# A change to a kernel

A Trainium2 kernel in Tile. Each change is traced through the code before it is run; then its result is given, and at the end why.

## The inputs

The reference program's inputs, by name, type and shape:

~~~text
x: float32 [6250, 256]
src: int32 [200000]
dst: int32 [200000]
L0_gnn_W: float32 [256, 256]
L0_gnn_b: float32 [256]
L0_mix_Wqkv: float32 [768, 256]
L0_mix_ln1_g: float32 [256]
L0_mix_ln1_b: float32 [256]
L0_mix_W1: float32 [256, 256]
L0_mix_b1: float32 [256]
L0_mix_W2: float32 [256, 256]
L0_mix_b2: float32 [256]
L0_mix_ln2_g: float32 [256]
L0_mix_ln2_b: float32 [256]
L0_ffn_gate_w: float32 [256, 8]
L0_ffn_gate_b: float32 [8]
L0_ffn_w1: float32 [8, 256, 1024]
L0_ffn_b1: float32 [8, 1024]
L0_ffn_w2: float32 [8, 1024, 256]
L0_ffn_b2: float32 [8, 256]
~~~

## The kernel

This version passes the check below. Parts that the changes do not touch are left out, as marked.

~~~python
from contextlib import ExitStack
import concourse.bass as bass
import concourse.tile as tile
from concourse import mybir
from concourse._compat import with_exitstack
# ... lines 6 to 12 stand in the diff
PSUM = bass.MemoryType.PSUM
DRAM = bass.MemoryType.DRAM
P = 128
N_NODES = 6250
N_EDGES = 200000
D = 256
NB = 49
TAIL = N_NODES - (NB - 1) * P
# ... lines 21 to 24 left out
LP, LR = 125, 25
LN = 8
SN, ST = 112, 7
# ... lines 28 to 30 left out
ND = (NB + 1) // 2
NDC = ND // 5
GN = 6
NG = 22
HID = NB * GN // 2
NGB = NB // 2
# ... lines 37 to 47 stand in the diff
CAP = 977
# ... lines 49 to 54 stand in the diff
    ctx: ExitStack,
    tc: tile.TileContext,
    x, src, dst, gnn_w, gnn_b, wqkv_t, ln1_g, ln1_b, w1_t, b1_c, w2_t, b2, ln2_g, ln2_b,
    gate_w, gate_b, fw1, fb1_c, fw2, fb2, out,
):
    nc = tc.nc
    V = nc.vector
    def rows(t):
        return P if t < NB - 1 else TAIL
    def node_rows(ap, t0, n):
        r = rows(t0)
        return ap[t0 * P:t0 * P + n * r, :].rearrange("(t p) d -> p t d", p=r)
    fours = [(t, 4) for t in range(0, NB - 1, 4)] + [(NB - 1, 1)]
    twos = [(t, 2) for t in range(0, NB - 1, 2)] + [(NB - 1, 1)]
    const = ctx.enter_context(tc.tile_pool(name="const", bufs=1))
    keep = ctx.enter_context(tc.tile_pool(name="keep", bufs=1))
    dram = ctx.enter_context(tc.tile_pool(name="dram", bufs=1, space=DRAM))
    def iota(pool, shape, name, pattern, base=0, mult=0, dtype=F32):
        o = pool.tile(shape, dtype, name=name)
# ... lines 74 to 97 stand in the diff
    kps = early.enter_context(tc.tile_pool(name="kvps", bufs=1, space=PSUM))
    LE = LR * SE
# ... lines 100 to 112 stand in the diff
    for f in fours[2:]:
        load_x(*f)
    nx = raw.tile([LP, 1], I32, name="nx")
# ... lines 116 to 124 stand in the diff
    V.memset(ones, 1.0)
    pid = iota(const, [P, NB], "pid", [[P, NB]], mult=1)
    valid = const.tile([P, NB], F32, name="valid")
    V.tensor_scalar(valid, pid, float(N_NODES) - 0.5, None, op0=OP.is_lt)
    iota8 = iota(const, [P, N_EXP], "iota8", [[1, N_EXP]])
    iota8p = const.tile([P, N_EXP], F32, name="iota8p")
    V.tensor_scalar(iota8p, iota8, float(N_EXP), None, op0=OP.add)
    rowb = iota(const, [P, P], "rowb", [[1, P]], dtype=BF16)
    hib = iota(const, [P, NB * GN], "hib", [[1, NB * GN]], base=-HID, dtype=BF16)
    nz = SLOTS // P
    blank = raw.tile([P, nz, 2], F32, name="blank")
    V.memset(blank[:, :, 0:1], 0.0)
# ... lines 137 to 143 stand in the diff
    kvb = keep.tile([P, 2, 132], F32, name="kvb")
    base = keep.tile([P, N_EXP], F32, name="base")
    V.memset(base, 0.0)
    mstat = keep.tile([P, 6, 2], F32, name="mstat")
    V.memset(mstat, 1.0)
    def rsqrt(pool, o, v, add, name, bufs=1):
        r, w = v.shape
        def t(k):
            return pool.tile([P, w], F32, name=f"rs_{k}{name}", tag=f"rs_{k}{name}", bufs=bufs)[:r]
        h, s, y = t("h"), t("s"), t("y")
        V.tensor_scalar(h, v, add, -0.5, op0=OP.add, op1=OP.mult)
        V.tensor_scalar(y.bitcast(I32), h.bitcast(I32), -0.5, float(0x5F3759DF - 2 ** 22 - 2 ** 30),
                        op0=OP.mult, op1=OP.add)
        for k in range(3):
            V.tensor_mul(s, y, y)
            V.tensor_mul(s, s, h)
            V.scalar_tensor_tensor(o if k == 2 else y, s, 1.5, y, op0=OP.add, op1=OP.mult)
    def bank():
        return mps.tile([P, 512], F32, name="mm", tag="mm")
    def pair(tag, bufs, name):
        return mx.tile([P, 2, D], F32, name=name, tag=tag, bufs=bufs)
# ... lines 165 to 170 left out
    oneb = raw.tile([P, 1], BF16, name="oneb")
# ... lines 172 to 176 left out
    V.tensor_scalar(p16i, p16i, 15, None, op0=OP.bitwise_and)
    p16 = raw.tile([P, 1], F32, name="p16")
    V.tensor_scalar(p16, p16i, float(LN), None, op0=OP.mult)
    off16 = iota(raw, [P, P], "off16", [[1, P]])
    V.tensor_scalar(off16, off16, p16, None, op0=OP.subtract)
    grp = iota(raw, [P, ST], "grp", [[-16, ST]], mult=1)
    grp2 = raw.tile([P, ST], F32, name="grp2")
    V.tensor_scalar(grp2, grp, 0.0, None, op0=OP.is_ge)
    V.scalar_tensor_tensor(grp, grp, 15.5, grp2, op0=OP.is_lt, op1=OP.mult)
    nxt = raw.tile([P, P], F32, name="nxt")
    V.tensor_scalar(nxt, jp, -1.0, None, op0=OP.is_equal)
    wrap = raw.tile([P, P], F32, name="wrap")
    V.tensor_scalar(wrap, jp, float(P - 1), None, op0=OP.is_equal)
    sel0 = raw.tile([P, P], F32, name="sel0")
    V.tensor_scalar(sel0, ones, pid[:, 0:1], None, op0=OP.mult)
# ... lines 192 to 197 stand in the diff
    goff = raw.tile([P, NGC], F32, name="goff")
    V.scalar_tensor_tensor(goff, nth, -float(EB), rid, op0=OP.mult, op1=OP.add)
    V.tensor_scalar(goff, goff, float(EB), float(P), op0=OP.add, op1=OP.mult)
    nfirst = raw.tile([P, NGC], F32, name="nfirst")
    V.tensor_scalar(nfirst, nth, 2.0 * P, -float(P), op0=OP.mult, op1=OP.add)
    gov = raw.tile([P, NGC], F32, name="gov")
    V.tensor_scalar(gov, rid, float(NGT) - 0.5, None, op0=OP.is_lt)
    pg = iota(raw, [P, NG], "pg", [[GN, NG]])
    V.tensor_scalar(pg[:, NG - 1:], pg[:, NG - 1:], -2.0, None, op0=OP.add)
    selg = raw.tile([P, NG], F32, name="selg")
    V.tensor_scalar(selg, pg, pid[:, 0:1], None, op0=OP.is_equal)
# ... lines 209 to 212 left out
    W = 5 * NG
    size = raw.tile([P, 1], F32, name="size")
    V.tensor_scalar(size, pid[:, 0:1], float(GN * (NG - 2)) - 0.5, -2.0, op0=OP.is_gt, op1=OP.mult)
    V.tensor_scalar(size, size, float(GN), None, op0=OP.add)
    hmask = raw.tile([P, 4, 32], F32, name="hmask")
    nc.gpsimd.iota(hmask, pattern=[[-32, 4], [0, 32]], base=0, channel_multiplier=1,
                   allow_small_or_imprecise_dtypes=True)
    hm2 = raw.tile([P, 4, 32], F32, name="hm2")
    V.tensor_scalar(hm2, hmask, 0.0, None, op0=OP.is_ge)
    V.scalar_tensor_tensor(hmask, hmask, 31.0, hm2, op0=OP.is_le, op1=OP.mult)
    vas = []
    for i in range(2):
        va = raw.tile([P, 2, 129], F32, name=f"va{i}")
# ... lines 226 to 232 stand in the diff
        nc.sync.dma_start(w, bass.AP(tensor=ap.tensor, offset=ap.offset, ap=[[0, P], [1, n]]))
        return w
    def columns(ap, name):
# ... lines 236 to 254 left out
    cr_ps = rps.tile([P, 512], F32, name="cr_ps")
    sm_ps = rps.tile([P, 512], F32, name="sm_ps")
    one_by_one = (dst.rearrange("(n o) -> n o", o=1), src.rearrange("(n o) -> n o", o=1))
    begin = raw.tile([P, NB + 1], F32, name="begin")
    V.memset(begin[:, NB:], float(N_EDGES))
# ... lines 260 to 264 left out
    def by_eights():
        for t0 in range(0, NB, 8):
            t1 = min(NB, t0 + 8)
# ... lines 268 to 274 stand in the diff
            V.scalar_tensor_tensor(nmr[:, t0:t1], mv[:, t0:t1, 0], -1.0, rstd[:, t0:t1], op0=OP.mult, op1=OP.mult)
            normed_to[0] = t1
            yield
    stats = by_eights()
    def row_weights():
        w = raw.tile([P, NB], F32, name="w", tag="w")
        V.tensor_mul(w, rstd, dinv)
# ... lines 282 to 322 stand in the diff
        V.tensor_copy(at0i, at0)
        ers = []
        def window(k):
            er = rw.tile([SN, SW], I32, name="er", tag="er", bufs=4)
            nc.gpsimd.indirect_dma_start(
                out=er, out_offset=None, in_=one_by_one[0],
                in_offset=bass.IndirectOffsetOnAxis(ap=at0i[:, k:k + 1], axis=0))
            ers.append(er)
        for k in range(4):
            window(k)
        yield from x_stats(24)
# ... lines 334 to 352 left out
        V.tensor_tensor(cnt, cnt, at0.unsqueeze(1).to_broadcast([SN, LN, ST]), op=OP.add)
        mask = raw.tile([SN, LN * ST, ST], F32, name="mask")
        V.tensor_tensor(mask, cnt.rearrange("p i k -> p (i k)").unsqueeze(2).to_broadcast([SN, LN * ST, ST]),
                        grp[:SN].unsqueeze(1).to_broadcast([SN, LN * ST, ST]), op=OP.mult)
        be_ps = cr_ps[:, 64:64 + NB]
        for i in range(LN):
            pick = rw.tile([P, P], F32, name="pick", tag="pick", bufs=1)
            V.tensor_scalar(pick, off16, float(i), None, op0=OP.is_equal)
            nc.tensor.matmul(be_ps, pick[:SN], mask[:, i * ST:(i + 1) * ST, :].rearrange("p k c -> p (k c)"),
                             start=(i == 0), stop=(i == LN - 1))
        yield
        V.tensor_copy(begin[:, :NB], be_ps)
        nx_ps = sm_ps[:, :NB]
# ... lines 366 to 372 stand in the diff
    def edge_lists():
        fb_ps = sm_ps[:, 64:64 + NGB]
        nc.tensor.matmul(fb_ps, sel0, begin[:, 1:2 * NGB:2], start=True, stop=True)
# ... lines 376 to 379 left out
        V.tensor_tensor(fd[:, 1:], fb[:, 1:], fb[:, :NGB - 1], op=OP.subtract)
        V.tensor_tensor(past, past, fd.unsqueeze(1).to_broadcast([P, NGC, NGB]), op=OP.mult)
        gst = raw.tile([P, NGC], F32, name="gst")
        V.tensor_reduce(gst, past, AX.X, OP.add)
# ... lines 384 to 402 left out
        def fetch(tiles, r, at):
            for w, a in zip(tiles, one_by_one):
                nc.gpsimd.indirect_dma_start(out=w[:r], out_offset=None, in_=a,
                                             in_offset=bass.IndirectOffsetOnAxis(ap=at, axis=0))
# ... lines 407 to 421 left out
        for c in range(NGC):
            if c % 4 == 0:
                et = [rps.tile([P, 512], F32, name="et_ps", tag="et_ps", bufs=2) for _ in range(2)]
            gd, gs = got.pop(c)
            gf, gf2 = gd.bitcast(F32), gs.bitcast(F32)
            V.tensor_scalar(gf, gd, nfirst[:, c:c + 1], None, op0=OP.subtract)
            V.tensor_copy(gf2, gs)
            yield
            for e, w in zip(et, (gf, gf2)):
                nc.tensor.transpose(e[:, c % 4 * P:(c % 4 + 1) * P], w, ident)
# ... lines 432 to 439 stand in the diff
            hs = rw.tile([P, 2 * P], I32, name="hs", tag="hs")
            kf = wd.bitcast(F32)
            V.tensor_scalar(kf[:W], wd[:W], node0[:W, c:c + 1], None, op0=OP.subtract)
            vl = rw.tile([P, 2 * P], F32, name="vl", tag="vl", bufs=1)
            V.tensor_scalar(vl[:W], kf[:W], 0.0, None, op0=OP.is_ge)
            V.scalar_tensor_tensor(vl[:W], kf[:W], gsize[:W], vl[:W], op0=OP.is_lt, op1=OP.mult)
            V.tensor_copy(vend[:W, c:c + 1], vl[:W, 2 * P - 1:])
            yield
            V.tensor_scalar(hs[:W], ws[:W], 7, None, op0=OP.arith_shift_right)
            V.tensor_scalar(ws[:W], ws[:W], P - 1, None, op0=OP.bitwise_and)
            V.scalar_tensor_tensor(kf[:W], hs[:W], float(GN), kf[:W], op0=OP.mult, op1=OP.add)
            yield
            V.scalar_tensor_tensor(kf[:W], kf[:W], -float(HID + 200), vl[:W], op0=OP.add, op1=OP.mult)
            V.tensor_scalar(kf[:W], kf[:W], 200.0, None, op0=OP.add)
            lf = hs.bitcast(F32)
            V.tensor_copy(lf[:W], ws[:W])
            yield
            for v, o in ((kf, hiT), (lf, loT)):
# ... lines 458 to 464 stand in the diff
    def checked():
        hl = LE // 2
        for i, w in ((0, hl), (1, hl - 1)):
            sh = rw.tile([LP, hl], BF16, name="sh", tag="sh", bufs=1)
            V.tensor_tensor(sh[:, :w], dl[:, i * hl:i * hl + w], dl[:, i * hl + 1:i * hl + w + 1], op=OP.is_gt)
            if w < hl:
                V.tensor_tensor(sh[:, w:], dl[:, LE - 1:], nx, op=OP.is_gt)
            V.tensor_reduce(odd[:LP, 5 * i:5 * i + 1], sh, AX.X, OP.add)
            yield
        V.tensor_reduce(odd[:W, 1:2], found["vend"][:W], AX.X, OP.add)
        V.tensor_reduce(odd[:SN, 2:3], found["full"], AX.X, OP.add)
        V.tensor_reduce(odd[:, 3:4], gov, AX.X, OP.add)
        wide = raw.tile([1, NGB], F32, name="wide")
# ... lines 478 to 483 stand in the diff
        yield from x_stats(NB)
# ... lines 485 to 492 stand in the diff
        if live:
            yield from lists
        V.tensor_add(lb_s, lb_s, b2_s)
        yield from checked()
    def blanks(t, n):
        r = min(P, SLOTS - t * P)
        slots = xbuf[t * P:t * P + n * r, :].rearrange("(t p) d -> p t d", p=r)
        for c in range(2):
            nc.sync.dma_start(slots[:, :, c * D:(c + 1) * D], zeros[:r].unsqueeze(1).to_broadcast([r, n, D]))
        nc.sync.dma_start(slots[:, :, 2 * D:], blank[:r, :n, :])
    def first_passes():
        NGR = len(twos)
        xts, xnts = {}, {}
        late = []
# ... lines 507 to 528 stand in the diff
                nc.tensor.matmul(kv_ps[:, g, :129], ek[:r, g * P:(g + 1) * P], va[:r, g, :],
                                 start=(t == 0 and g == 0), stop=(t == NB - 1 and g == 1))
        turned(0, normed(0))
        yield
        for gi in range(NGR):
            t0, n = twos[gi]
            r = rows(t0)
            nn = n * r
            load(gi + 3)
            xnt = xnts.pop(gi)
# ... lines 539 to 547 left out
            xn = normed(gi + 1) if gi + 1 < NGR else None
# ... lines 549 to 574 left out
    with tc.manual_schedule():
# ... lines 576 to 579 left out
        while any(live):
# ... lines 581 to 583 left out
            while live[0] and (f < FIRST * c or not live[1]):
                live[0] = next(F, "end") != "end"
                f += 1
# ... lines 587 to 593 stand in the diff
        badi = raw.tile([1, 1], I32, name="badi")
        V.tensor_scalar(badi, bad, 0.5, None, op0=OP.is_gt)
    rwx.close()
    flag = nc.values_load(badi[0:1, 0:1], min_val=0, max_val=1)
    with tc.If(flag == 1):
        with tc.tile_pool(name="gp", bufs=1, side="right") as gp:
            def gbank(name, w=P):
                return rps.tile([P, 512], F32, name=name, tag="et_ps", bufs=2)[:, :w]
            di = gp.tile([P, NC, P], I32, name="di")
            si = gp.tile([P, NC, P], I32, name="si")
# ... lines 604 to 625 left out
            def merged(i):
# ... lines 627 to 632 left out
                eq = gp.tile([P, P], F32, name="eq", tag="eq")
# ... lines 634 to 646 left out
            for c in range(NC):
                turned(c)
                with tc.For_i(0, P, 1) as i:
                    eq, toi = merged(i)
                    ct = gp.tile([P, 1], F32, name="ct", tag="ct")
                    V.tensor_reduce(ct, eq, AX.X, OP.add)
                    nc.gpsimd.indirect_dma_start(
                        out=deg_dram, out_offset=bass.IndirectOffsetOnAxis(ap=toi, axis=0),
                        in_=ct, in_offset=None, compute_op=OP.add)
            dg2 = gp.tile([P, AGR // P], F32, name="dg2")
# ... lines 657 to 683 stand in the diff
    with tc.tile_pool(name="ga", bufs=GB, side="right") as ga, \
            tc.tile_pool(name="de", bufs=2, side="right") as de, \
# ... lines 686 to 691 stand in the diff
        scatters = []
        def put_sum(t, ps):
# ... lines 694 to 774 stand in the diff
            t0 = twos[batch[0]][0]
            fullm = [P, m, N_EXP]
            def per_token(ap):
                return ap.unsqueeze(2).to_broadcast(fullm)
            def a3(name):
                return small([P, 4, N_EXP], name)[:, :m, :]
            def a2(name):
                return small([P, 4], name)[:, :m]
# ... lines 783 to 801 left out
            oh = a3("ohr")
# ... lines 803 to 810 left out
            pp = bank()
# ... lines 812 to 833 left out
            for b, (gi, i) in enumerate(tiles):
                r = rows(twos[gi][0])
                ins = nc.gpsimd.indirect_dma_start(
                    out=xbuf, out_offset=bass.IndirectOffsetOnAxis(ap=put[:r, b:b + 1], axis=0),
                    in_=slots[gi][:r, i, :], in_offset=None, bounds_check=SLOTS - 1, oob_is_err=False)
                tc.declare_no_dep(ins.ins, group="tokens", reason="each token has a slot of its own")
                tc.add_to_no_dep_group("tokens", ins.ins)
                yield
        def rounds():
            NGR = len(twos)
            xts, qs, ss, slots = {}, {}, {}, {}
            lgt = None
            def load(gi):
# ... lines 847 to 853 stand in the diff
            def of(gi):
                t0, n = twos[gi]
                return t0, n, rows(t0)
            def stats(s, r, n, at):
                for i in range(n):
                    six = small([P, 6], "six")
                    V.bn_stats(six[:r], s[:r, i, :])
                    V.bn_aggr(mstat[:r, at + i, :], six[:r])
            load(0)
            yield
            for k in range(-2, NGR):
                a = k + 2 if k + 2 < NGR else None
                b = k + 1 if 0 <= k + 1 < NGR else None
                c = k if k >= 0 else None
                while c is not None and any(twos[c][0] + i not in there for i in range(twos[c][1])):
# ... lines 869 to 877 stand in the diff
                if c is not None:
# ... lines 879 to 885 stand in the diff
                    q = qs[a]
                    ap_ = bank()[:, :264].rearrange("p (g w) -> p g w", g=2)
                    for g in range(2):
                        nc.tensor.matmul(ap_[:ar, g, :], q[:, g, i * ar:(i + 1) * ar], kvb[:, g, :],
                                         start=True, stop=True)
                    return ap_
                def attended(i, ap_):
# ... lines 893 to 904 stand in the diff
                if c is not None:
                    hp = bank().rearrange("p (c m) -> p c m", c=2)
                    for i in range(cn):
                        for h in range(2):
                            nc.tensor.matmul(hp[:cr, i, :], agt[:, h, i * cr:i * cr + cr], gnn_w_s[:, h, :],
                                             start=(h == 0), stop=(h == 1))
                if a is not None:
                    attended(0, ap0)
                    if an > 1:
                        ap1 = attend(1)
                yield
# ... lines 916 to 922 stand in the diff
                                               gnn_b_s[:cr], op0=OP.mult, op1=OP.add)
                yield
                if a is not None:
                    stats(ss[a], ar, an, 0)
                yield
                if c is not None:
                    V.scalar_tensor_tensor(slot[:cr, :cn, D:2 * D], ag[:cr, :cn, :], 0.0, xts.pop(c)[:cr, :cn, :],
# ... lines 930 to 939 stand in the diff
                def norm(o, s, r, n, at):
                    for i in range(n):
                        nc.scalar.activation(o[:r, i, :], s[:r, i, :], AF.Identity, bias=nb[:r, at + i:at + i + 1],
                                             scale=rs[:r, at + i:at + i + 1])
                if a is not None:
                    norm(ss[a], ss[a], ar, an, 0)
                if c is not None:
                    norm(slot[:, :, :D], slot[:, :, D:2 * D], cr, cn, 4)
                yield
                yield
# ... lines 950 to 956 stand in the diff
                    V.tensor_mul(s[:ar, :an, :], s[:ar, :an, :],
                                 ln1_g_s[:ar].unsqueeze(1).to_broadcast([ar, an, D]))
                if b is not None:
                    bt0, bn, br = of(b)
                    norm(ss[b], ss[b], br, bn, 2)
# ... lines 962 to 968 stand in the diff
                yield
                if a is not None:
                    hp = bank().rearrange("p (c m) -> p c m", c=2)
                    for g in range(2):
# ... lines 973 to 979 stand in the diff
                    V.tensor_mul(ss[b][:br, :bn, :], ss[b][:br, :bn, :],
                                 ln2_g_s[:br].unsqueeze(1).to_broadcast([br, bn, D]))
                yield
                if c is not None:
                    lp = bank()
                    for i in range(cn):
                        for h in range(2):
                            nc.tensor.matmul(lp[:cr, i * N_EXP:(i + 1) * N_EXP], xmt[:, h, i * cr:i * cr + cr],
                                             gate_s[:, h, :], start=(h == 0), stop=(h == 1))
                    if lgt is None:
# ... lines 990 to 992 left out
                    at = 2 * len(batch)
# ... lines 994 to 1016 left out
        G, Dn, S = gather(), dense(), rounds()
# ... lines 1018 to 1037 left out
    with tc.tile_pool(name="fw", bufs=2) as fw, tc.tile_pool(name="fc", bufs=1) as fc, \
            tc.tile_pool(name="fps", bufs=2, space=PSUM) as fps:
# ... lines 1040 to 1077 left out
        def group(e, have, i0, i1):
            w1e, w2e, xe, who, xets = have
            xet, at = xets[i0 // 4], i0 % 4 * P
            tiles = [(i, size_of(i)) for i in range(i0, i1)]
# ... lines 1082 to 1090 left out
            for j in range(0, len(tiles), 2):
                pair = tiles[j:j + 2]
# ... lines 1093 to 1100 left out
                parts = [(slice(0, len(pair)), P)] if pair[-1][1] == P else [(slice(0, 1), P), (slice(1, 2), last)]
# ... lines 1102 to 1119 left out
        for e in range(N_EXP):
            group(e, have, 0, 4)
            coming = prepare(e + 1) if e + 1 < N_EXP else None
# ... lines 1123 to 1131 left out
def kernel(**inputs):
# ... lines 1133 to 1152 left out
    for name in _INS:
        a = _np.ascontiguousarray(arrays[name])
        sent[f"in_{name}"] = a
        args.append(nc.dram_tensor(f"in_{name}", a.shape, mybir.dt.from_np(a.dtype), kind="ExternalInput").ap())
    args.append(nc.dram_tensor("out_0", (N_NODES, D), F32, kind="ExternalOutput").ap())
# ... lines 1158 to 1161 left out
~~~

## The check

Each version is built for the chip and then run in the instruction-level simulator with its race detector on. The run must end, and the outputs must be finite and agree with the reference within bounds. A version can fail by a data race, a semaphore race, a deadlock, NaN or inf, wrong values, a read of memory that it has not written, or a refusal by the build. The simulator fills memory that was never written with NaN and refuses most reads of bytes that still belong to an earlier tile. Tile gives a tile its slot at its first write; tiles of one tag take their slots in the order in which the code first writes them, while other ready work may be reordered; a deadlock over slots is found when the kernel is built.

## Change 1, to the kernel above

~~~diff
--- before.py
+++ after.py
@@ -6,7 +6,8 @@
 F32 = mybir.dt.float32
 BF16 = mybir.dt.bfloat16
 I32 = mybir.dt.int32
-U16 = mybir.dt.uint16
+U8 = mybir.dt.uint8
+FR = mybir.dt.float32r
 AF = mybir.ActivationFunctionType
 OP = mybir.AluOpType
 AX = mybir.AxisListType
@@ -37,11 +38,12 @@
 EB = 34
 NGT = NGB * EB
 NGC = (NGT + P - 1) // P
-GB = 13
-LAG = 11
+GB = 9
+LAG = 7
+AHEAD = 4
 SIDE = 0.74
 NX = 6
-FIRST = 0.92
+FIRST = 0.79
 ROW = 2 * D + 2
 N_EXP = 8
 DFF = 1024
@@ -49,6 +51,7 @@
 SLOTS = N_EXP * CAP
 NCT = (CAP + P - 1) // P
 EPS = 1e-5
+MOST = 250
 FAR = 1.0e6
 @with_exitstack
 def graph_block_kernel(
@@ -74,24 +77,40 @@
         nc.gpsimd.iota(o, pattern=pattern, base=base, channel_multiplier=mult,
                        allow_small_or_imprecise_dtypes=True)
         return o
-    g_dram = dram.tile([N_NODES, D], F32, name="g_dram")
+    g_dram = dram.tile([N_NODES, 2 * D], F32, name="g_dram")
     agg = dram.tile([AGR, D], F32, name="agg")
     deg_dram = dram.tile([AGR, 1], F32, name="deg_dram")
+    idx_dram = dram.tile([P, NGC * P], I32, name="idx_dram")
     q_dram = dram.tile([len(twos), P, 2, 2 * P], F32, name="q_dram")
     xbuf = dram.tile([SLOTS, ROW], F32, name="xbuf")
     main = ExitStack()
     lists = main.enter_context(tc.tile_pool(name="lists", bufs=1))
-    idx = lists.tile([P, NGC * P], I32, name="idx")
-    rel = lists.tile([P, NGC * P], F32, name="rel")
-    hiT = lists.tile([P, NDC, 2, 5 * NG], F32, name="hiT")
-    loT = lists.tile([P, NDC, 2, 5 * NG], F32, name="loT")
+    rel = lists.tile([P, NGC * P], BF16, name="rel")
+    hiT = lists.tile([P, NDC, 5 * NG, 2], BF16, name="hiT")
+    loT = lists.tile([P, NDC, 5 * NG, 2], BF16, name="loT")
     big = main.enter_context(tc.tile_pool(name="big", bufs=1))
-    tab = big.tile([P, NB, D], F32, name="tab")
+    tabs = {}
+    def table(t):
+        k = t // 8
+        if k not in tabs:
+            where = (3, 4, 5, 0, 1, 2, 6)[k]
+            tabs[k] = big.tile([P, min(8, NB - 8 * k), 2 * D], FR, name="tab", tag=f"T{where}")
+            if k == NB // 8:
+                V.memset(tabs[k], 0.0)
+        return tabs[k], t - 8 * k
+    def rows_of(t0, n):
+        o, at = table(t0)
+        return o[:rows(t0), at:at + n, :]
+    def source(t):
+        o, at = table(t)
+        return o[:, at, :]
+    xs_in = [big.tile([P, 16, D], F32, name="x_in", tag=f"T{k}") for k in range(3)]
     wpool = main.enter_context(tc.tile_pool(name="wts", bufs=1))
     mx = main.enter_context(tc.tile_pool(name="mx", bufs=1))
     mps = main.enter_context(tc.tile_pool(name="mmps", bufs=3, space=PSUM))
     early = ExitStack()
     raw = early.enter_context(tc.tile_pool(name="raw", bufs=1, side="right"))
+    x_last = raw.tile([P, 1, D], F32, name="x_last")
     rwx = ExitStack()
     rw = rwx.enter_context(tc.tile_pool(name="raww", bufs=2, side="right"))
     rps = early.enter_context(tc.tile_pool(name="rawps", bufs=1, space=PSUM))
@@ -100,13 +119,16 @@
     dl = raw.tile([LP, LE], I32, name="dl")
     for p0, p1 in ((0, 32), (32, 64), (64, 96), (96, LP)):
         nc.sync.dma_start(dl[p0:p1], dst[p0 * LE:p1 * LE].rearrange("(p e) -> p e", e=LE))
-    V.memset(tab[:, NB - 1, :], 0.0)
+    V.memset(x_last, 0.0)
     def load_w(ap, o, name, pool=wpool):
         w = pool.tile([P, 2, o], F32, name=name)
         nc.sync.dma_start(w, ap.rearrange("(c p) o -> p c o", p=P))
         return w
+    def x_in(t0, n):
+        r = rows(t0)
+        return x_last[:r] if t0 == NB - 1 else xs_in[t0 // 16][:r, t0 % 16:t0 % 16 + n, :]
     def load_x(t0, n):
-        nc.sync.dma_start(tab[:rows(t0), t0:t0 + n, :], node_rows(x, t0, n))
+        nc.sync.dma_start(x_in(t0, n), node_rows(x, t0, n))
     for f in fours[:2]:
         load_x(*f)
     wqkv_s = load_w(wqkv_t, 3 * D, "wqkv_s", raw)
@@ -116,9 +138,10 @@
     V.memset(nx, 9999)
     nc.sync.dma_start(nx[:LP - 1], dst[LE:].rearrange("(p e) -> p e", e=LE)[:, 0:1])
     reps = iota(raw, [P, SN * ST], "reps", [[LN, SN * ST]], dtype=mybir.dt.int16)
-    jp = iota(const, [P, P], "jp", [[1, P]], mult=-1, dtype=I32)
-    ident = const.tile([P, P], F32, name="ident")
-    V.tensor_scalar(ident, jp, 0.0, None, op0=OP.is_equal)
+    jp = iota(raw, [P, P], "jp", [[1, P]], mult=-1, dtype=I32)
+    identr = const.tile([P, P], FR, name="ident")
+    ident = identr.bitcast(F32)
+    V.tensor_scalar(identr, jp, 0.0, None, op0=OP.is_equal)
     upto = const.tile([P, P], F32, name="upto")
     V.tensor_scalar(upto, jp, 0.0, None, op0=OP.is_ge)
     ones = const.tile([P, P], F32, name="ones")
@@ -137,7 +160,7 @@
     V.memset(blank[:, :, 1:2].bitcast(I32), int(FAR))
     zeros = raw.tile([P, D], F32, name="zeros")
     V.memset(zeros, 0.0)
-    mv = keep.tile([P, NB, 2], F32, name="mv")
+    mv = raw.tile([P, NB, 2], F32, name="mv")
     rstd = keep.tile([P, NB], F32, name="rstd")
     nmr = keep.tile([P, NB], F32, name="nmr")
     dinv = keep.tile([P, NB], F32, name="dinv")
@@ -192,6 +215,7 @@
     V.tensor_scalar(sel0, sel0, 0.0, None, op0=OP.is_equal)
     past = iota(raw, [P, NGC, NGB], "past", [[P, NGC], [-EB, NGB]], mult=1)
     V.tensor_scalar(past, past, 0.0, None, op0=OP.is_ge)
+    idx = raw.tile([P, NGC * P], I32, name="idx")
     nth = raw.tile([P, NGC], F32, name="nth")
     V.tensor_reduce(nth, past, AX.X, OP.add)
     rid = iota(raw, [P, NGC], "rid", [[P, NGC]], mult=1)
@@ -226,7 +250,7 @@
         V.memset(va[:, :, 128:129], 1.0)
         vas.append(va)
     V.memset(mv, 0.0)
-    odd = raw.tile([P, 6], F32, name="odd")
+    odd = raw.tile([P, 7], F32, name="odd")
     V.memset(odd, 0.0)
     def spread(ap, pool, name, n=D):
         w = pool.tile([P, n], F32, name=name)
@@ -268,7 +292,7 @@
             for t in range(t0, t1):
                 r = rows(t)
                 six = rw.tile([P, 6], F32, name="six", tag="six", bufs=2)
-                V.bn_stats(six[:r], tab[:r, t, :])
+                V.bn_stats(six[:r], x_in(t, 1)[:, 0, :])
                 V.bn_aggr(mv[:r, t, :], six[:r])
                 yield
             rsqrt(raw, rstd[:, t0:t1], mv[:, t0:t1, 1], EPS, f"x{t0}")
@@ -282,41 +306,51 @@
         nb = raw.tile([P, NB], F32, name="nb", tag="nb")
         V.scalar_tensor_tensor(nb, mv[:, :, 0], -1.0, w, op0=OP.mult, op1=OP.mult)
         return w, nb
-    def graph_rows(t0, n, w, nb, load):
+    def in_parts(t0, n, z):
+        o = rows_of(t0, n)
+        nc.scalar.copy(o[:, :, :D], z)
+        yield
+        V.tensor_tensor(o[:, :, D:], z, o[:, :, :D].bitcast(F32), op=OP.subtract)
+    def graph_rows(t0, n, w, nb, xs, whole):
         r = rows(t0)
-        if load:
-            nc.sync.dma_start(tab[:r, t0:t0 + n, :], node_rows(x, t0, n))
-        for t in range(t0, t0 + n):
-            V.tensor_scalar(tab[:r, t, :], tab[:r, t, :], w[:r, t:t + 1], nb[:r, t:t + 1], op0=OP.mult, op1=OP.add)
+        for i in range(n):
+            V.tensor_scalar(xs[:, i, :], xs[:, i, :], w[:r, t0 + i:t0 + i + 1], nb[:r, t0 + i:t0 + i + 1],
+                            op0=OP.mult, op1=OP.add)
+        if whole:
+            nc.sync.dma_start(node_rows(agg, t0, n), xs)
         yield
-        nc.sync.dma_start(node_rows(g_dram, t0, n), tab[:r, t0:t0 + n, :])
-        if load:
-            nc.sync.dma_start(node_rows(agg, t0, n), tab[:r, t0:t0 + n, :])
+        yield from in_parts(t0, n, xs)
+        nc.sync.dma_start(node_rows(g_dram, t0, n), rows_of(t0, n).bitcast(F32))
         yield
     def all_of(g):
         for _ in g:
             pass
     found = {}
+    idxs = []
+    def sources(c):
+        if c < NGC:
+            idxs.append(lists.tile([P, P], I32, name="idxc", tag="idxc", bufs=2))
+            nc.sync.dma_start(idxs[c], idx_dram[:, c * P:(c + 1) * P])
     def search():
         lastf = raw.tile([LP, LR], F32, name="lastf")
         V.tensor_copy(lastf, dl[:, SE - 1::SE])
-        hs = SN * ST // 2
+        cuts = (0, 4, ST)
         sums2 = [rps.tile([P, 512], F32, name="et_ps", tag="et_ps", bufs=2) for _ in range(2)]
         for g in range(LR):
             lt = rw.tile([LP, SN * ST], BF16, name="lt", tag="lt", bufs=2)
             V.tensor_scalar(lt, reps[:LP], lastf[:, g:g + 1], None, op0=OP.is_gt)
             for h in range(2):
-                nc.tensor.matmul(sums2[h][0:1, :hs], oneb[:LP], lt[:, h * hs:(h + 1) * hs],
-                                 start=(g == 0), stop=(g == LR - 1))
+                c0, c1 = cuts[h] * SN, cuts[h + 1] * SN
+                nc.tensor.matmul(sums2[h][0:1, :c1 - c0], oneb[:LP], lt[:, c0:c1], start=(g == 0), stop=(g == LR - 1))
             if g % 3 == 2:
                 yield
-        before = raw.tile([1, SN * ST], F32, name="before")[:, :2 * hs].rearrange("p (h w) -> p h w", h=2)
-        V.tensor_copy(before[:, 0, :], sums2[0][0:1, :hs])
-        nc.scalar.copy(before[:, 1, :], sums2[1][0:1, :hs])
+        before = big.tile([P, 16, D], F32, name="before", tag="T5")[0:1, :ST, :SN]
+        for h, copy in enumerate((V.tensor_copy, nc.scalar.copy)):
+            c0, c1 = cuts[h:h + 2]
+            copy(before[:, c0:c1, :], sums2[h][0:1, :(c1 - c0) * SN].rearrange("p (k n) -> p k n", n=SN))
         yield
-        flat = before.rearrange("p h w -> p (h w)")
         for k in range(ST):
-            nc.tensor.matmul(cr_ps[:SN, k:k + 1], flat[:, k * SN:(k + 1) * SN], ones[0:1, 0:1], start=True, stop=True)
+            nc.tensor.matmul(cr_ps[:SN, k:k + 1], before[:, k, :], ones[0:1, 0:1], start=True, stop=True)
         at0 = raw.tile([SN, ST], F32, name="at0")
         V.tensor_scalar(at0, cr_ps[:SN, :ST], float(SE), float(N_EDGES - SW), op0=OP.mult, op1=OP.min)
         at0i = raw.tile([SN, ST], I32, name="at0i")
@@ -366,7 +400,7 @@
         nc.tensor.matmul(nx_ps, nxt, begin[:, :NB], start=True, stop=False)
         nc.tensor.matmul(nx_ps, wrap, begin[:, 1:], start=False, stop=True)
         yield
-        deg = raw.tile([P, NB], F32, name="deg")
+        deg = found["deg"] = raw.tile([P, NB], F32, name="deg")
         V.tensor_tensor(deg, nx_ps, begin[:, :NB], op=OP.subtract)
         rsqrt(raw, dinv, deg, 1.0, "d")
         yield
@@ -432,8 +466,13 @@
             ask(c + 2)
             yield
             if c % 4 == 3 or c == NGC - 1:
+                done = slice((c - c % 4) * P, (c + 1) * P)
                 for o, e in zip((rel, idx), et):
-                    nc.scalar.copy(o[:, (c - c % 4) * P:(c + 1) * P], e[:, :(c % 4 + 1) * P])
+                    nc.scalar.copy(o[:, done], e[:, :(c % 4 + 1) * P])
+                nc.sync.dma_start(idx_dram[:, done], idx[:, done])
+                if c == 3:
+                    sources(0)
+                    sources(1)
                 yield
         for c in range(NDC):
             wd, ws = got.pop(NGC + c)
@@ -458,7 +497,7 @@
                 et_ps = rps.tile([P, 512], F32, name="et_ps", tag="et_ps", bufs=2)
                 for h in range(2):
                     nc.tensor.transpose(et_ps[:, h * W:(h + 1) * W], v[:W, h * P:(h + 1) * P], ident[:W, :W])
-                nc.scalar.copy(o[:, c].rearrange("p h g -> p (h g)"), et_ps[:, :2 * W])
+                nc.scalar.copy(o[:, c], et_ps[:, :2 * W].rearrange("p (h g) -> p g h", h=2))
             ask(NGC + c + 2)
             yield
         V.scalar_tensor_tensor(vend[:W], first[:W], float(N_EDGES - 2 * P) - 0.5, vend[:W], op0=OP.is_lt, op1=OP.mult)
@@ -478,6 +517,8 @@
         V.tensor_tensor(wide, begin[:1, 2:2 * NGB + 1:2], begin[:1, 1:2 * NGB:2], op=OP.subtract)
         V.tensor_scalar(wide, wide, float(EB * P) + 0.5, None, op0=OP.is_gt)
         V.tensor_reduce(odd[:1, 4:5], wide, AX.X, OP.add)
+        V.tensor_scalar(found["deg"], found["deg"], MOST + 0.5, None, op0=OP.is_gt)
+        V.tensor_reduce(odd[:, 6:7], found["deg"], AX.X, OP.add)
         yield
     def first_chain():
         yield from search()
@@ -485,8 +526,15 @@
         w, nb = row_weights()
         lists = edge_lists()
         live = True
-        for f in twos:
-            for _ in graph_rows(*f, w, nb, False):
+        again = {}
+        def load_again(k):
+            if k < len(twos) and 40 <= twos[k][0] < NB - 1:
+                t0, n = twos[k]
+                again[t0] = pair("G", 3, "xr")
+                nc.sync.dma_start(again[t0], node_rows(x, t0, n))
+        for k, (t0, n) in enumerate(twos):
+            load_again(k + 2)
+            for _ in graph_rows(t0, n, w, nb, again.get(t0, x_in(t0, n)), False):
                 yield
                 if live:
                     live = next(lists, "end") != "end"
@@ -507,22 +555,22 @@
         def load(gi):
             if NX <= gi < NGR:
                 t0, n = twos[gi]
-                xts[gi] = pair("X", 4, "xt")
+                xts[gi] = pair("X", 3, "xt")
                 nc.sync.dma_start(xts[gi][:rows(t0), :n, :], node_rows(x, t0, n))
         def normed(gi):
             t0, n = twos[gi]
             r = rows(t0)
             all_of(x_stats(t0 + n))
-            xn = pair("S", 3, "xn")
+            xn = pair("S", 2, "xn")
             for i in range(n):
-                v = xts[gi][:r, i, :] if gi >= NX else tab[:r, t0 + i, :]
+                v = xts[gi][:r, i, :] if gi >= NX else x_in(t0 + i, 1)[:, 0, :]
                 nc.scalar.activation(xn[:r, i, :], v, AF.Identity,
                                      bias=nmr[:r, t0 + i:t0 + i + 1], scale=rstd[:r, t0 + i:t0 + i + 1])
             return xn
         def turned(gi, xn):
             t0, n = twos[gi]
             tp = turn(xn, rows(t0), n)
-            xnts[gi] = pair("B", 4, "xnt")
+            xnts[gi] = pair("B", 3, "xnt")
             nc.scalar.copy(xnts[gi][:, :, :n * rows(t0)], tp[:, :, :n * rows(t0)])
         def outer(t, r, ek, va):
             for g in range(2):
@@ -587,7 +635,7 @@
         for g in range(2):
             V.tensor_tensor(kvb[:, g, 0:128], kv_ps[:, g, 0:128], hmask.rearrange("p a b -> p (a b)"), op=OP.mult)
             V.tensor_scalar(kvb[:, g, 128:132], hmask[:, :, 0], kv_ps[:, g, 128:129], None, op0=OP.mult)
-        odd_ps = sm_ps[:, 192:198]
+        odd_ps = sm_ps[:, 192:199]
         nc.tensor.matmul(odd_ps, ones, odd, start=True, stop=True)
         bad = raw.tile([1, 1], F32, name="bad")
         V.tensor_reduce(bad, odd_ps[:1], AX.X, OP.add)
@@ -657,27 +705,34 @@
             nc.sync.dma_start(dg2, deg_dram.rearrange("(t p) o -> p (t o)", p=P))
             rsqrt(gp, dinv, dg2[:, :NB], 1.0, "g")
             w, nb = row_weights()
-            for f in twos:
-                all_of(graph_rows(*f, w, nb, True))
+            for t0, n in twos:
+                xs = gp.tile([P, 2, D], F32, name="xs", tag="xs")[:rows(t0), :n, :]
+                nc.sync.dma_start(xs, node_rows(x, t0, n))
+                all_of(graph_rows(t0, n, w, nb, xs, True))
             for c in range(NC):
                 turned(c)
                 with tc.For_i(0, P, 1) as i:
                     eq, toi = merged(i)
                     gi = gp.tile([P, 1], I32, name="gi", tag="gi")
                     V.tensor_copy(gi, sc[:, bass.ds(i, 1)])
-                    g3 = gp.tile([P, D], F32, name="g3", tag="g3")
+                    g3 = gp.tile([P, 2 * D], FR, name="g3", tag="g3")
                     nc.gpsimd.indirect_dma_start(
                         out=g3, out_offset=None, in_=g_dram,
                         in_offset=bass.IndirectOffsetOnAxis(ap=gi, axis=0))
+                    eb = gp.tile([P, P], FR, name="eb", tag="eb")
+                    V.tensor_copy(eb, eq)
                     sp_ = gbank("sp_", D)
-                    nc.tensor.matmul(sp_, eq, g3, start=True, stop=True)
+                    for h in range(2):
+                        nc.tensor.matmul(sp_, eb, g3[:, h * D:(h + 1) * D], start=(h == 0), stop=(h == 1))
                     sm = gp.tile([P, D], F32, name="smg", tag="smg")
                     V.tensor_copy(sm, sp_)
                     nc.gpsimd.indirect_dma_start(
                         out=agg, out_offset=bass.IndirectOffsetOnAxis(ap=toi, axis=0),
                         in_=sm, in_offset=None, compute_op=OP.add)
             for t0, n in fours:
-                nc.sync.dma_start(tab[:rows(t0), t0:t0 + n, :], node_rows(agg, t0, n))
+                xs = gp.tile([P, 4, D], F32, name="xs4", tag="xs4")[:rows(t0), :n, :]
+                nc.sync.dma_start(xs, node_rows(agg, t0, n))
+                all_of(in_parts(t0, n, xs))
             V.memset(rel, -1.0)
             V.memset(hiT, 400.0)
     early.close()
@@ -686,6 +741,7 @@
             tc.tile_pool(name="gaps", bufs=2, space=PSUM) as gps, \
             tc.tile_pool(name="deps", bufs=1, space=PSUM) as dps, \
             tc.tile_pool(name="bups", bufs=2, space=PSUM) as bps, \
+            tc.tile_pool(name="rounds", bufs=2, side="right") as rd, \
             tc.manual_schedule():
         sums = {}
         there = set()
@@ -694,81 +750,102 @@
             gi = t // 2
             if gi not in sums:
                 sums[gi] = pair("G", 3, "ag")
-            nc.scalar.copy(sums[gi][:, t % 2, :], ps)
+            nc.scalar.copy(sums[gi][:, t % 2, :], ps[:, :D])
+            V.tensor_tensor(sums[gi][:, t % 2, :], ps[:, D:], sums[gi][:, t % 2, :], op=OP.add)
             there.add(t)
-        def onehots(u, p):
+        def onehots(lists, p):
+            o = []
+            for name, row, w, t in (("lo", rowb, P, lists[0]), ("hi", hib, NB * GN, lists[1])):
+                one = de.tile([P, 4, w], BF16, name=name, tag=name)
+                V.tensor_tensor(one.rearrange("p g (w t) -> p g w t", t=2),
+                                row.rearrange("p (w t) -> p w t", t=2).unsqueeze(1).to_broadcast([P, 4, w // 2, 2]),
+                                t[:, 4 * p:4 * p + 4, :].unsqueeze(2).to_broadcast([P, 4, w // 2, 2]), op=OP.is_equal)
+                o.append(one)
+            return o
+        def twice(u):
             c, b = divmod(u, 5)
             o = []
-            for g in (2 * p, 2 * p + 1):
-                for h in range(2):
-                    col = b * NG + g
-                    lo = de.tile([P, P], BF16, name="lo", tag="lo", bufs=8)
-                    V.tensor_scalar(lo, rowb, loT[:, c, h, col:col + 1], None, op0=OP.is_equal)
-                    hi = de.tile([P, NB * GN], BF16, name="hi", tag="hi", bufs=8)
-                    V.tensor_scalar(hi, hib, hiT[:, c, h, col:col + 1], None, op0=OP.is_equal)
-                    o.append((lo, hi))
+            for name, t in (("lo2", loT), ("hi2", hiT)):
+                two = de.tile([P, 2 * NG, 2], BF16, name=name, tag=name)
+                nc.scalar.copy(two, t[:, c, b * NG:(b + 1) * NG, :].rearrange("p g h -> p (g h)").unsqueeze(2)
+                               .to_broadcast([P, 2 * NG, 2]))
+                o.append(two)
             return o
         def dense():
-            mats, made = {}, None
+            mats, made, parts = {}, None, {}
             acc_ps = None
             half = NG // 2
+            def share(p):
+                return (p - 1) * NB // (half - 1), p * NB // (half - 1)
+            def widened(u, p):
+                s0, s1 = share(p)
+                o = parts[p] = de.tile([P, 5, P], FR, name="A_r", tag="A_r")
+                nc.scalar.copy(o[:, :s1 - s0, :], mats[u][:, s0:s1, :])
+            two = twice(0)
             for u in range(ND + 1):
                 for p in range(half):
                     if u >= 1 and p >= 1:
-                        A = mats[u - 1]
                         if p == 1:
-                            acc_ps = dps.tile([P, D], F32, name="ps_d", tag="ps_d")
-                        for hi in range((p - 1) * NB // (half - 1), p * NB // (half - 1)):
-                            nc.tensor.matmul(acc_ps, A[:, hi, :], tab[:, hi, :], start=(hi == 0), stop=(hi == NB - 1))
+                            acc_ps = dps.tile([P, 2 * D], F32, name="ps_d", tag="ps_d")
+                            nc.tensor.matmul(acc_ps, identr, source(2 * (u - 1)), start=True, stop=False)
+                        A, (s0, s1) = parts.pop(p), share(p)
+                        for hi in range(s0, s1):
+                            nc.tensor.matmul(acc_ps, A[:, hi - s0, :], source(hi), start=False, stop=(hi == NB - 1))
                     coming = None
                     if u < ND:
                         if p == 0:
-                            mats[u] = de.tile([P, NB, P], F32, name="A", tag="A")
-                        coming = (u, p, onehots(u, p))
+                            mats[u] = de.tile([P, NB, P], U8, name="A", tag="A")
+                        coming = (u, p, onehots(two, p))
+                        if p == half - 1 and u + 1 < ND:
+                            two = twice(u + 1)
                     if made is not None:
-                        uu, pp, oh = made
+                        uu, pp, (lo, hi) = made
                         for i in range(2):
                             g = 2 * pp + i
                             w = GN if g < NG - 2 else 4
                             at = GN * g if g < NG - 1 else P - 4
                             bp = bps.tile([P, 512], F32, name="bp", tag="bp")
                             for h in range(2):
-                                lo, hi = oh[2 * i + h]
-                                nc.tensor.matmul(bp[:, :NB * GN], lo, hi, start=(h == 0), stop=(h == 1))
+                                nc.tensor.matmul(bp[:, :NB * GN], lo[:, 2 * i + h, :], hi[:, 2 * i + h, :],
+                                                 start=(h == 0), stop=(h == 1))
                             nc.scalar.copy(mats[uu][:, :, at:at + w],
                                            bp[:, :NB * GN].rearrange("p (s k) -> p s k", k=GN)[:, :, :w])
-                        if pp == half - 1:
-                            V.tensor_tensor(mats[uu][:, 2 * uu, :], mats[uu][:, 2 * uu, :], ident, op=OP.add)
                     made = coming
+                    if u >= 1 and p < half - 1:
+                        widened(u - 1, p + 1)
                     if u >= 1 and p == half - 1:
                         put_sum(2 * (u - 1), acc_ps)
                     yield
         def gather():
-            tiles = {}
+            tiles, ohs = {}, {}
             ps = None
             for j in range(NGT + LAG):
                 if j < NGT:
-                    gt = ga.tile([P, D], F32, name="gt", tag="gt")
+                    gt = tiles[j] = ga.tile([P, 2 * D], FR, name="gt", tag="gt")
                     nc.gpsimd.indirect_dma_start(
                         out=gt, out_offset=None, in_=g_dram,
-                        in_offset=bass.IndirectOffsetOnAxis(ap=idx[:, j:j + 1], axis=0))
-                    oh = ga.tile([P, P], F32, name="oh", tag="oh")
-                    V.tensor_scalar(oh, rowb, rel[:, j:j + 1], None, op0=OP.is_equal)
-                    tiles[j] = (gt, oh)
+                        in_offset=bass.IndirectOffsetOnAxis(ap=idxs[j // P][:, j % P:j % P + 1], axis=0))
+                    if j % P == P - 1:
+                        sources(j // P + 2)
                 i = j - LAG
+                m = i + AHEAD
+                if 0 <= m < NGT and m % 2 == 0:
+                    oh = ga.tile([P, 2, P], FR, name="oh", tag="oh", bufs=3)
+                    V.tensor_tensor(oh, rowb.unsqueeze(1).to_broadcast([P, 2, P]),
+                                    rel[:, m:m + 2].unsqueeze(2).to_broadcast([P, 2, P]), op=OP.is_equal)
+                    ohs[m], ohs[m + 1] = oh[:, 0, :], oh[:, 1, :]
                 if i >= 0:
                     k, e = divmod(i, EB)
                     t = 2 * k + 1
                     if e == 0:
-                        ps = gps.tile([P, D], F32, name="ps", tag="ps")
-                        nc.tensor.matmul(ps, ident, tab[:, t, :], start=True, stop=False)
-                    gt, oh = tiles.pop(i)
-                    nc.tensor.matmul(ps, oh, gt, start=False, stop=(e == EB - 1))
+                        ps = gps.tile([P, 2 * D], F32, name="ps", tag="ps")
+                        nc.tensor.matmul(ps, identr, source(t), start=True, stop=False)
+                    nc.tensor.matmul(ps, ohs.pop(i), tiles.pop(i), start=False, stop=(e == EB - 1))
                     if e == EB - 1:
                         put_sum(t, ps)
                 yield
         def small(shape, name, bufs=2, dtype=F32):
-            return mx.tile(shape, dtype, name=name, tag=name, bufs=bufs)
+            return rd.tile(shape, dtype, name=name, tag=name, bufs=bufs)
         def routing(batch, lgt, slots):
             tiles = [(gi, i) for gi in batch for i in range(twos[gi][1])]
             m = len(tiles)
@@ -847,7 +924,7 @@
                 if gi < NGR:
                     t0, n = twos[gi]
                     r = rows(t0)
-                    xts[gi] = pair("X", 4, "xt")
+                    xts[gi] = pair("X", 3, "xt")
                     nc.sync.dma_start(xts[gi][:r, :n, :], node_rows(x, t0, n))
                     qs[gi] = pair("Q", 2, "q")
                     nc.sync.dma_start(qs[gi][:, :, :n * r], q_dram[gi, :, :, :n * r])
@@ -869,9 +946,8 @@
                     yield
                 yield
                 if a is not None:
-                    load(a + 1)
                     at0, an, ar = of(a)
-                    s = ss[a] = pair("S", 3, "s")
+                    s = ss[a] = pair("S", 2, "s")
                     for i in range(an):
                         nc.scalar.activation(s[:ar, i, :], xts[a][:ar, i, :], AF.Identity,
                                              bias=nmr[:ar, at0 + i:at0 + i + 1], scale=rstd[:ar, at0 + i:at0 + i + 1])
@@ -879,7 +955,7 @@
                     ct0, cn, cr = of(c)
                     ag = sums.pop(c)
                     tp = turn(ag, cr, cn)
-                    agt = pair("B", 4, "agt")
+                    agt = pair("B", 3, "agt")
                     nc.scalar.copy(agt[:, :, :cn * cr], tp[:, :, :cn * cr])
                 yield
                 def attend(i):
@@ -893,12 +969,10 @@
                     z = small([P, 2, 4], "z")
                     V.tensor_scalar(z[:ar], ap_[:ar, :, 128:132], 1e-6, None, op0=OP.add)
                     V.reciprocal(z[:ar], z[:ar])
-                    u = small([P, D], "u", bufs=1)
-                    V.tensor_tensor(
-                        u[:ar].rearrange("p (g h m) -> p g h m", g=2, h=4),
-                        ap_[:ar, :, 0:128].rearrange("p g (h m) -> p g h m", h=4),
-                        z[:ar].unsqueeze(3).to_broadcast([ar, 2, 4, 32]), op=OP.mult)
-                    V.tensor_add(ss[a][:ar, i, :], ss[a][:ar, i, :], u[:ar])
+                    u = ap_[:ar, :, 0:128].rearrange("p g (h m) -> p g h m", h=4)
+                    V.tensor_tensor(u, u, z[:ar].unsqueeze(3).to_broadcast([ar, 2, 4, 32]), op=OP.mult)
+                    V.tensor_add(ss[a][:ar, i, :].rearrange("p (g m) -> p g m", g=2),
+                                 ss[a][:ar, i, :].rearrange("p (g m) -> p g m", g=2), ap_[:ar, :, 0:128])
                 if a is not None:
                     ap0 = attend(0)
                 yield
@@ -916,7 +990,7 @@
                 if a is not None and an > 1:
                     attended(1, ap1)
                 if c is not None:
-                    slot = slots[c] = mx.tile([P, 2, ROW], F32, name="slot", tag="slot", bufs=3)
+                    slot = slots[c] = rd.tile([P, 2, ROW], F32, name="slot", tag="slot", bufs=3)
                     V.tensor_copy(slot[:, :cn, 2 * D + 1].bitcast(I32), pid[:, ct0:ct0 + cn])
                     for i in range(cn):
                         V.scalar_tensor_tensor(ag[:cr, i, :], hp[:cr, i, :], dinv[:cr, ct0 + i:ct0 + i + 1],
@@ -930,10 +1004,12 @@
                                            op0=OP.max, op1=OP.add)
                     nc.sync.dma_start(node_rows(out, ct0, cn), slot[:cr, :cn, D:2 * D])
                     stats(slot[:, :, D:2 * D], cr, cn, 4)
+                if a is not None:
+                    load(a + 1)
                 yield
                 rs = small([P, 6], "rs")
                 nb = small([P, 6], "nb")
-                rsqrt(mx, rs, mstat[:, :, 1], EPS, "r", bufs=1)
+                rsqrt(rd, rs, mstat[:, :, 1], EPS, "r", bufs=1)
                 V.scalar_tensor_tensor(nb, mstat[:, :, 0], -1.0, rs, op0=OP.mult, op1=OP.mult)
                 yield
                 yield
@@ -950,7 +1026,7 @@
                 if a is not None:
                     nn = an * ar
                     tp = turn(ss[a], ar, an)
-                    x1t = pair("B", 4, "x1t")
+                    x1t = pair("B", 3, "x1t")
                     for h in range(2):
                         nc.scalar.activation(x1t[:, h, :nn], tp[:, h, :nn], AF.Identity, bias=be1_c[:, h:h + 1],
                                              scale=g1_c[:, h:h + 1])
@@ -962,7 +1038,7 @@
                 yield
                 if c is not None:
                     tp = turn(slot[:, :, :D], cr, cn)
-                    xmt = pair("B", 4, "xmt")
+                    xmt = pair("B", 3, "xmt")
                     nc.scalar.copy(xmt[:, :, :cn * cr], tp[:, :, :cn * cr])
                 if a is not None:
                     V.tensor_add(s[:ar, :an, :], s[:ar, :an, :], lb_s[:ar].unsqueeze(1).to_broadcast([ar, an, D]))
@@ -973,7 +1049,7 @@
                         for h in range(2):
                             nc.tensor.matmul(hp[:, g, :nn], w1_s[:, h, g * P:(g + 1) * P], x1t[:, h, :nn],
                                              start=(h == 0), stop=(h == 1))
-                    ht = pair("B", 4, "ht")
+                    ht = pair("B", 3, "ht")
                     for g in range(2):
                         nc.scalar.activation(ht[:, g, :nn], hp[:, g, :nn], AF.Gelu, bias=b1_s[:, g:g + 1])
                 if b is not None:
~~~

### Trace

1. The diff, in order.
 - Constants: U16 becomes U8 and FR is added. GB is 9, LAG 7, AHEAD 4, FIRST 0.79 and MOST 250.
 - DRAM: g_dram is twice as wide and idx_dram is new. rel, hiT and loT become BF16, and the last two get shape [P, NDC, 110, 2].
 - tab becomes seven table tiles on tags T0 to T6; x sits in T0 to T2, and x_last is in raw.
 - jp, mv and idx live in raw, ident is a view of the FR tile, and odd has 7 columns.
 - graph_rows splits each row into two FR halves. `before` uses T5, and idxc has two slots.
 - x rows 40 to 47 are loaded again on tag G.
 - Rings: X goes from 4 to 3, S from 3 to 2, B from 4 to 3. small and slot move to pool rd.
 - The fallback branch, dense, gather, put_sum, attended and the place of load(a + 1) change.

2. Tags T0 to T6. An x tile is 16*256*4 = 16384 B and a table is 8*512*4 = 16384 B, so sizes match. `where = (3, 4, 5, 0, 1, 2, 6)[k]` puts rows 0-23 in T3 to T5, which hold no x. Row 24 opens table 3 in T0 (x rows 0-15, consumed). Row 32 opens T1 (x rows 16-31, consumed). Row 40 opens T2: x rows 32-39 are consumed, and rows 40-47 come from `again`. No chain read of an x tile follows its replacement.

3. Does load_again keep within three G slots? At k=18 it loads rows 40, at k=19 rows 42, at k=20 rows 44, while rows 40 are being used. At k=21 rows 46 reuse the slot of rows 40, whose reads were issued in the previous trip. Row 48 is excluded by `< NB - 1` and comes from x_last.

4. Does first_passes read x after the in-place scaling? For gi < 6 normed reads x_in rows 0-11 raw, and graph_rows overwrites them after search, x_stats(NB) and row_weights. FIRST = 0.79 slows this side. Search yields 8 times over g, then again after `before` and through the window and count steps, and each two rows of graph_rows add four yields. normed(5) falls in trip gi=4. The yields inside a trip stand partly in lines 549-574, left out, so the count cannot be finished; the printed yields give no overrun.

5. `before`: cuts (0, 4, 7) give 448 and 336 columns, both at most 512. Column k*112+n becomes before[0, k, n], and the matmul takes before[:, k, :], 112 wide. Its T5 tile is last read long before row 16 opens table 2.

6. Tail rows: source(48) reads 128 partitions while in_parts writes 106. `V.memset(tabs[k], 0.0)` for k = 6 fills the rest at first use. The fallback writes the same 106 rows, so the zeros stay.

7. FR operands. The table is written by a ScalarE copy and a VectorE subtract with FR outputs. identr, A_r, oh and eb are written as FR by engines. Is the gather from F32 g_dram into FR gt legal? The Trainium skill, in the DMA page, says a float32r destination always casts and only SWDGE may cast; both gathers are issued from gpsimd. The store to g_dram is on sync, but its source is bitcast to F32, so no cast occurs there. Whether the builder takes a memset of an FR tile, the Trainium skill does not say.

8. Index lists. At c=3 columns 0-511 are in idx_dram, then sources(0) and sources(1) read 0-255. In gather j=127 issues its DMA, then sources(2) takes the slot of idxs[0], which is not read again. j=639 calls sources(6); j=767 calls sources(7), which `c < NGC` drops. j=815 reads idxs[6], column 47. The second idx_dram store (c=6) precedes these in code.

9. gather rings. At j=3, m=0 makes the first oh; i=0 is at j=7, when m=4. Live pairs are then 0, 2 and 4, three slots. At i=2 pair 6 reuses pair 0, last read at i=1. gt has 8 live in 9 slots. At the end m=814 covers 815, and rel has 896 columns.

10. rel in BF16: 0 to 127 are exact, larger integers never round below 128, and negatives remain negative. hiT holds -147 to 146, 200 or 400, all safe.

11. dense. share gives at most 5 blocks, and p=10 gives 44 to 49. At u=1, p=0 `made` is (0, 10): its PSUM result is copied to mats[0] before widened(0, 1). At p=1 parts.pop(1) is used, then widened(0, 2). A_r has two slots and at most two live. mats[u] reuses mats[u-2], last read at trip u-1, p=9. At u=25 nothing is made anew, and acc_ps finishes row 48. U8 entries are bounded by degree, and degree above 250 sets odd[:, 6].

12. One-hots: lists are indexed 2g+h, the slice starts at 4p, and lo[:, 2i+h] is 2(2p+i)+h. For p=10 the slice ends at 44, the width of lo2. 294 is even, so the pair view has 147 by 2. The copy into hiT maps (h g) to g h, matching its shape.

13. PSUM: ps and ps_d are 512 fp32, one bank. mps 3, gps 2, dps 1 and bps 2 make 8. The Trainium skill's PSUM page names a collision when two engines touch one bank; in put_sum the VectorE add needs the ScalarE result in sums, which orders them. attended has only one PSUM input per VectorE instruction (z and ss are in SBUF) and writes fp32.

14. Rings in rounds. With X at 3, k=0 holds x0, x1, x2; pop(0) is read before load(3) at its new place, after the `if c` block. Q holds a and a+1. B: ht takes agt's slot after the hp matmuls, and the next agt takes x1t's after the w1 matmuls. S: a and b are live; the last read of ss[b] lies in lines 994-1016, left out. The lines printed for c never name ss, so no third live tile is shown.

15. deg is overwritten in checked, after rsqrt read it. odd_ps 192:199 is 7 wide. In the fallback each xs is loaded before graph_rows, and both g3 halves accumulate into one group before sp_ is read.

16. Space: big grows from 49 KiB to 98 KiB, while lists, mx and later de shrink (A from 2 times 24.5 KiB to 12.25 KiB if it was F32). Raw is partly left out, so the early total cannot be formed.

17. Weighing. No printed line yields a fault. The riskiest new access is the reuse of T0 to T2 by tables while x is still needed, closed by the `where` order and by `40 <= twos[k][0]`. Remaining doubt lies in early SBUF space, the FR memset and the trip count of step 4. The forecast is a pass.

Verdict before the run: it passes the check (chance of passing: 73 in 100).

### Result

The version was refused by the build.

~~~text
AssertionError: memset: ap has dtype dt.float32r, which MEMSET cannot write (the compiler back end fails NEFF generation with NCC_IXCG864, an ISA check); memset a float32 bitcast of the access pattern instead, ap.bitcast(dt.float32), which fills it with the constant's float32 bits (a float32r matmul truncates the low 12 mantissa bits of whatever the tile holds)
  line 322, in graph_rows: yield from in_parts(t0, n, xs)
  line 310, in in_parts: o = rows_of(t0, n)
  line 102, in rows_of: o, at = table(t0)
  line 99, in table: V.memset(tabs[k], 0.0)
~~~

## Trying a fix

The message refuses a memset whose output is dt.float32r, and line 99 is `V.memset(tabs[k], 0.0)`. `table` makes every tile with dtype FR, but the memset runs only for `k == NB // 8`, that is k = 6. So tables 0 to 5 are made without it, and the build stops when `in_parts` asks `rows_of` for row 48. Step 7 left this open and step 6 took the fill for granted. The zeros must stay: `source(48)` spans 128 partitions while `in_parts` writes 106. A repair can fill the same bytes through a float32 view, whose zero bits lose nothing when a float32r matmul truncates them. The other printed FR tiles, `identr`, `A_r`, `oh`, `eb`, `gt` and `g3`, are never memset; `rel` and `hiT` are BF16.

~~~diff
--- before.py
+++ after.py
@@ -97,5 +97,5 @@
             tabs[k] = big.tile([P, min(8, NB - 8 * k), 2 * D], FR, name="tab", tag=f"T{where}")
             if k == NB // 8:
-                V.memset(tabs[k], 0.0)
+                V.memset(tabs[k].bitcast(F32), 0.0)
         return tabs[k], t - 8 * k
     def rows_of(t0, n):
~~~

The memset now writes float32 zeros over the same 2048 bytes per partition of T6, before `in_parts` fills 106 rows, so the refusal should go and the order of writes is unchanged. No space is added. The build had not yet traced the fallback branch, the FR gathers, `dense` or the rings of `rounds`, so a second fault may have been hidden there, and early SBUF space is still uncounted. A pass is more likely than not. Chance of passing: 72 in 100.

The patched version was refused by the build.

~~~text
ValueError: Not enough space for pool "gp" with 26.09375 kb per partition, max_allocated=0 in MemoryType.SB. There was 25.65625 kb per partition left
  Pool allocated at kernel.py:647
  line 1235, in kernel: graph_block_kernel(tc, *args)
~~~

### A second try, on top of the first

The first fault is gone: the memset is accepted, and a fault that it hid now shows. Pool `gp` of the fallback branch asks for 26.09375 KiB per partition and 25.65625 KiB is left, so it is 0.4375 KiB, or 448 bytes, too large. The change added to `gp` the tag `xs` at 2*256*4 = 2048 bytes, the tag `xs4` at 4096 and `eb` at 512, and doubled `g3` from 1024 to 2048. The two x buffers are never needed together: the last `xs` is done with in `graph_rows` before the loops, and `xs4` is first written after them. With `bufs=1`, each tag still holds a slot of its own. A repair has to free 448 bytes; one shared tag takes the larger size, 4096, and frees 2048.

~~~diff
--- before.py
+++ after.py
@@ -731,5 +731,5 @@
                         in_=sm, in_offset=None, compute_op=OP.add)
             for t0, n in fours:
-                xs = gp.tile([P, 4, D], F32, name="xs4", tag="xs4")[:rows(t0), :n, :]
+                xs = gp.tile([P, 4, D], F32, name="xs4", tag="xs")[:rows(t0), :n, :]
                 nc.sync.dma_start(xs, node_rows(agg, t0, n))
                 all_of(in_parts(t0, n, xs))
~~~

`gp` falls to 24.09375 KiB, below the 25.65625 KiB left. Each tile of tag `xs` waits for the last use of the one before it, and no earlier tile is read after a later one is written, so the shared slot brings no deadlock over slots. The pools `ga`, `de` and `rounds` come after `early` is closed and may still not fit, since `wts` is only partly printed. The FR gathers are also untried. Chance of passing: 66 in 100.

The patched version passed the check.

The run confirms that the float32 fill is accepted and that all pools fit, those opened after `early` closes included. The result does not say whether the run took the fallback branch, and the patched version was not run on a chip. The patch cures the two faults and gives up no part of the change: the `xs4` loads read `agg` after the loops have added to it, when the last `xs` is done with.

## Why change 1 failed

The message gives the deciding rule: MEMSET may not have a float32r output, though it may fill the same bytes as float32. Before the change the padding row belonged to `tab`, an F32 tile, so its memset was legal.

The second rule is that a pool reserves the slots of all its tags, even where their tiles are never live together. Before the change the fallback loaded rows straight into `tab`, and `gp` held no tile for them.

On a chip. The build refuses this version, so no program exists and nothing reaches a chip.

The trace in hindsight. Step 7 met the place and left it open. Step 6 had already closed the tail rows by quoting that same memset, so it was assumed legal, and the verdict counted it as residual doubt. Step 17 is wrong to say that no printed line yields a fault: the memset in `table` is printed, and the build refuses it. The printed code shows that this is the only memset on an `FR` tile. The other new `FR` tiles are filled by copies, ALU operations or gathers, and none of those shows that MEMSET may write the type. Knowledge of the rule in the message decides the case from the quoted line.

Step 16 left the early total open, and there lay the second fault. Left-out lines do prevent a full sum, but the new tiles of `gp` are printed. Step 15 went through the fallback's `xs` tiles for order and not for space.

Step 4 is wrong in a count: `graph_rows` yields three times for each entry of `twos`, once after the scaling, once inside `in_parts` and once after the store to `g_dram`, not four times. This has no part in either refusal. The patched version passes with those yields as they are.

To carry over. When a change retypes a tile to float32r, check every instruction that writes it, memsets of padding rows included, for whether that instruction may produce the type. The build refuses a memset with a float32r output and accepts the same fill through a float32 bitcast. When a change adds tiles to a pool or enlarges them, sum the slots of all tags, those of a rarely taken branch included.
